# Latent attention with rotary keys, then a top-6 routed mixture of experts

A Trainium2 kernel in raw Bass, and a series of changes to it. Each change is traced through the code, then its result is given.

The kernel runs as a sequence of blocks, each with one hand-written program for every engine that it uses, ordered by explicit semaphores. `attention` forms scores and weighted latents per head with the tensor engine, while the scalar engine takes exponentials and GPSIMD computes the low part of each probability. `mixture` projects 16 token tiles, picks six experts per token in the three tile ranges of `GROUP`, scatters rows to DRAM and runs shared and routed experts through double-buffered PSUM banks. `combine` loads six ranked rows per token into eight `got` buffers, adds them with their weights into `x` and stores each tile. `Chain` makes an engine wait for its own previous instruction, and credits added at the start of `mixture` let the first trips pass their waits.

## The inputs

The reference program's inputs, by name, type and shape:

~~~text
L0_attn_x: float32 [1, 2048, 256]
L0_attn_q_a_w: float32 [682, 256]
L0_attn_q_a_ln: float32 [682]
L0_attn_q_b_w: float32 [2048, 682]
L0_attn_kv_a_w: float32 [96, 256]
L0_attn_kv_a_ln: float32 [32]
L0_attn_kv_b_w: float32 [3072, 32]
L0_attn_o_w: float32 [256, 2048]
L0_ffn_gate_w: float32 [256, 32]
L0_ffn_w_gate: float32 [32, 256, 176]
L0_ffn_w_up: float32 [32, 256, 176]
L0_ffn_w_down: float32 [32, 176, 256]
L0_ffn_sw_gate: float32 [256, 352]
L0_ffn_sw_up: float32 [256, 352]
L0_ffn_sw_down: float32 [352, 256]
L0_c: float32 [1, 256]
L0_wmod: float32 [256, 1536]
~~~

## The kernel

This version passes the check below. Parts that the changes do not touch are left out, as marked.

~~~python
from contextlib import ExitStack
import numpy as np
import concourse.bass as bass
from concourse import mybir
F32 = mybir.dt.float32
F32R = mybir.dt.float32r
F16 = mybir.dt.float16
I32 = mybir.dt.int32
U32 = mybir.dt.uint32
ALU = mybir.AluOpType
ACT = mybir.ActivationFunctionType
AX = mybir.AxisListType
ds = bass.ds
P = 128
S = 2048
D = 256
T = S // P
DK = D // P
H = 16
ROPE = 64
HALF = ROPE // 2
C = 32
QK = 128
V = 128
KA = ROPE + C
KS = KA + 1
QR = 682
RT = -(-QR // P)
RL = QR - (RT - 1) * P
HC = H * C
QC = 512
E = 32
TOPK = 6
GROUPS = 4
EPG = E // GROUPS
M = 176
MH = M // 2
RW = D + 1 + TOPK
WIN = DK * 2 * M
WOUT = 2 * D
SLOT_TILES = S * TOPK // P + E
STEPS_V = 4 * 4 + 2
MX = 2 * T
SCALE = float(1.0 / np.sqrt(np.float32(QK)))
STEPS = 32
P_SCALE = 2.0 ** 14
C_SCALE = 16.0
CP = 64
NB = 8
class Chain:
    def __init__(self, engine, semaphore):
        self.engine, self.semaphore, self.before, self.now = engine, semaphore, 0, 0
    def __call__(self, instruction):
        instruction.then_inc(self.semaphore, 1)
        self.now += 1
        self.engine.wait_ge(self.semaphore, self.before + self.now)
    def enter(self, i, each):
        self.start, self.each = self.before + self.now, each
        self.before, self.now = self.start + i * each, 0
    def leave(self, end, unit=1):
        assert self.now == self.each * unit, (self.now, self.each, unit)
        self.before, self.now = self.start + end * self.each, 0
def program(nc, a, out):
    top = ExitStack()
    with top:
        def sb(stack, name, cols, dt=F32, parts=P):
            return stack.enter_context(nc.sbuf_tensor(name, [parts, cols], dt))
# ... lines 68 to 75 left out
        slots_dram = nc.dram_tensor("expert_rows", [E * S + 4 * P, RW], F32, kind="Internal").ap()
        ranked_dram = nc.dram_tensor("ranked_out", [SLOT_TILES * P + TOPK * S, D], F32, kind="Internal").ap()
# ... lines 78 to 90 left out
def mods_and_weights(nc, a, x, ident, ones, mod, wov, hT, weff, c_hi, c_lo, cosq, sinq, k_hi, k_lo, cbar):
    st = ExitStack()
    with st:
        def sb(name, cols, dt=F32):
            return st.enter_context(nc.sbuf_tensor(name, [P, cols], dt))
        def pb(name, banks=1):
            return st.enter_context(nc.psum_tensor(name, [P, 512 * banks], F32))
        def sem(name):
            return st.enter_context(nc.semaphore(name))
# ... lines 100 to 168 left out
        NLW = 9
        @block.sync
        def _(sp):
            sp.sem_inc(a_mm, 2)
            sp.dma_start(ccol[:, 0:DK], a["c"]).then_inc(ld_mod, 16)
            sp.dma_start(x[:, :].rearrange("p (t d) -> p t d", t=T),
                         a["x"].rearrange("(t p) d -> p t d", p=P)).then_inc(ld_x, 16)
            sp.dma_start(wmod.rearrange("p (k n) -> p k n", k=DK),
                         a["wmod"].rearrange("(k p) n -> p k n", p=P)).then_inc(ld_mod, 16)
            sp.dma_start(wqaT[:, :].rearrange("p (k n) -> p k n", k=DK),
                         a["wqaT"].rearrange("(k p) n -> p k n", p=P)).then_inc(ld_w, 16)
            sp.dma_start(wkvT[:, :].rearrange("p (k n) -> p k n", k=DK),
                         a["wkvT"].rearrange("(k p) n -> p k n", p=P)).then_inc(ld_w, 16)
            sp.dma_start(lnkv[:, :], a["lnkv"]).then_inc(ld_w, 16)
            sp.dma_start(cosq[0:ROPE, :], a["cos"]).then_inc(ld_w, 16)
            sp.dma_start(sinq[0:ROPE, :], a["sin"]).then_inc(ld_w, 16)
            sp.dma_start(wqa[:, 0:(RT - 1) * D].rearrange("p (k n) -> p k n", n=D),
                         a["wqa"][0:(RT - 1) * P, :].rearrange("(k p) n -> p k n", p=P)).then_inc(ld_w, 16)
            sp.dma_start(wqa[0:RL, (RT - 1) * D:RT * D], a["wqa"][(RT - 1) * P:QR, :]).then_inc(ld_w, 16)
            sp.dma_start(lnq[:, :], a["lnq"]).then_inc(ld_w, 16)
            sp.dma_start(woT, a["woT"]).then_inc(ld_w, 16)
            sp.dma_start(wv, a["wv"]).then_inc(fold_ready, 16)
            sp.wait_ge(consts, 4)
            sp.dma_start(fold[ROPE:P, :].rearrange("p (h n) -> p h n", h=H)[:, :, ROPE:KA],
                         a["wk"].rearrange("p (h n) -> p h n", h=H)).then_inc(fold_ready, 16)
            with sp.Fori(0, H // 2) as trip_no:
                h = trip_no * 2
                for u in range(2):
                    sp.wait_ge(a_mm, h + u + 1)
                    sp.dma_start(wqb[:, u * QR:(u + 1) * QR],
                                 a["wqb"][:, ds((h + u) * QR, QR)]).then_inc(ld_qb[u], 16)
        @block.gpsimd
        def _(gp):
            step = Chain(gp, pool)
            step(gp.memset(ident[:, :], 0.0))
            step(gp.affine_select(out=ident[:, :], in_=ident[:, :], compare_op=ALU.not_equal, fill=1.0,
                                  base=0, pattern=[[-1, P]], channel_multiplier=1))
            step(gp.memset(ones[:, :], 1.0))
            step(gp.memset(k_hi[KA:KS, :].bitcast(F32), 1.0))
            step(gp.memset(k_lo[KA:KS, :].bitcast(F32), 0.0))
            step(gp.memset(fold[:, :], 0.0))
            step(gp.memset(caug[:, :], 0.0))
            step(gp.memset(caug[:, :].rearrange("p (t n) -> p t n", t=T)[:, :, C:C + 1], 1.0))
            step(gp.tensor_copy(fold[0:ROPE, :].rearrange("p (h n) -> p h n", h=H)[:, :, 0:ROPE],
                                ident[0:ROPE, 0:ROPE].rearrange("p (h n) -> p h n", h=1).to_broadcast([ROPE, H, ROPE])))
            gp.sem_inc(consts, 4)
        @block.scalar
        def _(act):
            act.wait_ge(ld_mod, 32)
            act.activation(ccol[:, DK:2 * DK], ccol[:, 0:DK], ACT.Exp, scale=-1.0).then_inc(exp_c, 1)
            act.wait_ge(var_ready, 1)
            act.activation(rstd[:, :], tmp16[:, 0:T], ACT.Sqrt).then_inc(rstd_ready, 1)
# ... lines 221 to 305 left out
            def keep_latent(n, u):
                v.wait_ge(kv_mm, n + 3)
                v.tensor_copy(ckv[:, ds(n * KA, KA)], pk[u][:, 0:KA]).then_inc(kv_ready, 1)
# ... lines 309 to 466 left out
def attention(nc, hT, weff, c_hi, c_lo, cosq, sinq, k_hi, k_lo, ident, a, routing, slots_dram, cbar):
    st = ExitStack()
    with st:
        def sb(name, cols, dt=F32):
            return st.enter_context(nc.sbuf_tensor(name, [P, cols], dt))
        def pb(name, cols=QC):
            return st.enter_context(nc.psum_tensor(name, [P, cols], F32))
        def sem(name):
            return st.enter_context(nc.semaphore(name))
# ... lines 476 to 525 left out
        def x_use(m, what):
            return 5 * m + 4 + [("turn", 0), ("project", 1), ("row", 0), ("row", 1), ("project", 0)].index(what)
        block = st.enter_context(nc.Block())
        @block.sync
        def _(sp):
            rows = slots_dram.rearrange("(n p r) d -> n p (r d)", p=P, r=4)
            sp.wait_ge(zero_rows, 4)
            with sp.Fori(0, E * S // (4 * P) + 1) as n:
                sp.dma_start(rows[ds(n, 1), :, :].rearrange("a p n -> (a p) n"), zeros[:, :]).then_inc(zeroed, 16)
            gate, lower, limits, numbers, tokens, own, regions = routing
            for k in range(DK):
                sp.dma_start(gate[:, k * E:(k + 1) * E], a["gate"][k * P:(k + 1) * P, :]).then_inc(zeroed, 16)
            for name, tensor in (("lower", lower), ("limits", limits), ("numbers", numbers), ("tokens", tokens), ("own", own),
                                 ("regions", regions)):
                sp.dma_start(tensor[:, :], a[name]).then_inc(zeroed, 16)
            sp.wait_ge(zeroed, 16 * (E * S // (4 * P) + 1 + DK + 6))
        @block.gpsimd
        def _(gp):
            gp.memset(prob_scale[:, :], float(np.log(P_SCALE))).then_inc(zero_rows, 1)
            gp.wait_ge(zero_rows, 1)
            for u in range(2):
                gp.memset(q_lo[u][KA:KS, :].bitcast(F32), 0.0).then_inc(zero_rows, 1)
                gp.wait_ge(zero_rows, u + 2)
            gp.memset(zeros[:, :], 0.0).then_inc(zero_rows, 1)
            with gp.Fori(0, H) as h:
                for s in range(STEPS):
                    n = h * STEPS + s
                    gp.wait_ge(p_ready, n + 3)
                    gp.wait_ge(o_mm, n + 1)
                    gp.tensor_tensor(prob_lo[s % NB][:, :], prob[s % 2][:, :], prob_hi[s % NB][:, :],
                                     ALU.subtract).then_inc(lo_ready, 1)
        @block.scalar
        def _(act):
            w3 = weff[:, :].rearrange("p (k n) -> p k n", k=DK)
            def copy_wq(h):
                act.copy(wq[:, :].rearrange("p (k n) -> p k n", k=DK), w3[:, :, ds(h * KA, KA)]).then_inc(wq_ready, 1)
            def head(h, more=True):
                for s in range(STEPS):
                    n = h * STEPS + s
                    act.wait_ge(s_mm, n + 1)
                    act.wait_ge(lo_ready, n + 1)
                    act.wait_ge(o_mm, n + 1)
                    act.activation(prob[s % 2][:, :], p_s[s % 2][:, :], ACT.Exp, bias=prob_scale[:, :],
                                   scale=SCALE)
                    act.activation(prob_hi[s % NB][:, :], p_s[s % 2][:, :], ACT.Exp, bias=prob_scale[:, :],
                                   scale=SCALE).then_inc(p_ready, 1)
                    if s == 9 and more:
                        act.wait_ge(x_mm, x_use(2 * h, ("project", 1)) + 1)
                        copy_wq(h + 1)
            act.preload_act_table(ACT.Exp)
            copy_wq(0)
            with act.Fori(0, H - 1) as h:
                head(h)
            head(H - 1, more=False)
        @block.vector
        def _(v):
            step = Chain(v, vec)
            def project(m, c, half, use):
                tok = slice((2 * half + c) * QC, (2 * half + c + 1) * QC)
# ... lines 585 to 603 left out
            def row(c, half, use):
                v.wait_ge(x_mm, use + 1)
                v.tensor_copy(q_hi[half][KA:KS, c * QC:(c + 1) * QC], p_x[0:1, :]).then_inc(x_used, 1)
            def copy_out(m):
                v.wait_ge(o_mm, 16 * m + 16 + NB)
                v.tensor_copy(att_t[:, :], p_o[:, :]).then_inc(o_copied, 1)
# ... lines 610 to 618 left out
            def half_head(h, half, first=False, more=True, after=True):
                m = 2 * h + half
                for g in range(4):
                    if g == 0 and not first:
                        copy_out(m - 1)
                    for todo in plan(g, first, more, after):
# ... lines 625 to 656 left out
            turn(1, H - 1, 5 * 2 * H - 1)
        @block.tensor
        def _(pe):
            for s, n in ((x_used, 1), (q_ready, 1), (max_used, 2), (p_ready, 2), (lo_ready, 2), (o_mm, NB), (o_copied, 1)):
# ... lines 661 to 683 left out
            def turn(m, use):
# ... lines 685 to 688 left out
                last.then_inc(x_mm, 1)
            def scores(part, kt, m, half, rows_use):
                if part == 0:
                    if kt == 0:
                        pe.wait_ge(x_used, rows_use + 2)
                    pe.wait_ge(p_ready, 16 * m + kt + 1)
                keys = slice(kt * P, (kt + 1) * P)
                kk, qq = ((k_hi, q_hi), (k_hi, q_lo), (k_lo, q_hi))[part]
                for j in range(2):
                    last = pe.matmul(p_s[kt % 2][:, j * QC:(j + 1) * QC], kk[0:KS, keys],
                                     qq[half][0:KS, j * QC:(j + 1) * QC], start=(part == 0), stop=(part == 2))
                if part == 2:
                    last.then_inc(s_mm, 1)
            def weigh(kt, m):
                pe.wait_ge(lo_ready, 16 * m + kt + 3)
                if kt == 0:
                    pe.wait_ge(o_copied, m + 1)
                for part, (cc, pp) in enumerate(((c_hi, prob_hi[kt % NB]), (c_lo, prob_hi[kt % NB]),
                                                 (c_hi, prob_lo[kt % NB]))):
                    for j in range(2):
                        last = pe.matmul(p_o[j * CP:(j + 1) * CP, :], cc[:, kt * CP:(kt + 1) * CP],
                                         pp[:, j * QC:(j + 1) * QC], start=(kt == 0 and part == 0),
                                         stop=(kt == 15 and part == 2))
                last.then_inc(o_mm, 1)
            def half_head(h, half, first=False, more=True, after=True):
                m = 2 * h + half
                for g in range(4):
                    at = plan(g, first, more, after)
                    for slot in range(12):
                        kt, part = 4 * g + 2 + slot // 3, slot % 3
                        if kt < 16:
                            scores(part, kt, m, half, None)
                        elif more:
                            scores(part, kt - 16, m + 1, 1 - half, x_use(m, ("row", 1)))
                        for what in at[slot]:
                            kind, c = what
# ... lines 725 to 735 left out
                        weigh(kt, m)
            pe.wait_ge(zero_rows, 3)
            for c in range(2):
                project(c, 0, 0, c)
            for n in range(MX):
                maximum(n, 0, 0)
            for c in range(2):
                row(c, 0, 2 + c)
            for kt in range(2):
                for part in range(3):
                    scores(part, kt, 0, 0, 3)
            project(0, 0, 1, 4)
            half_head(0, 0, first=True)
            half_head(0, 1)
            with nc.Fori(1, H - 1, engines=[pe.engine], hint_back_edge=True) as h:
                half_head(h, 0)
                half_head(h, 1)
            half_head(H - 1, 0, after=False)
            half_head(H - 1, 1, more=False, after=False)
            turn(2 * H - 1, 5 * 2 * H - 1)
def ffn(nc, a, x, ident, mod, wov, cbar, routing, slots_dram, ranked_dram, out):
    outer = ExitStack()
    with outer:
        weight = outer.enter_context(nc.sbuf_tensor("weight", [P, T * 8], F32))
        mixture(nc, a, x, ident, mod, wov, cbar, routing, weight, slots_dram, ranked_dram)
        combine(nc, x, weight, ranked_dram, out)
def mixture(nc, a, x, ident, mod, wov, cbar, routing, weight, slots_dram, ranked_dram):
    st = ExitStack()
    with st:
        def sb(name, cols, dt=F32, parts=P):
            return st.enter_context(nc.sbuf_tensor(name, [parts, cols], dt))
        def pb(name):
            return st.enter_context(nc.psum_tensor(name, [P, 512], F32))
        def sem(name):
            return st.enter_context(nc.semaphore(name))
        U = 8
        UNITS = 2 * T
        PADG = 16
        PADE = E + 8
        GROUP = ((0, 2), (2, 8), (8, 16))
        gate, lower, limits, numbers, tokens, own, regions = routing
        ones = sb("ones2", P)
        chosen_before = [regions] + [sb(f"chosen_before{n}", E) for n in range(len(GROUP))]
        ws = [sb("ws0", WIN + WOUT), sb("ws1", WIN + WOUT)]
        ctb = [sb("ctb0", HC), sb("ctb1", HC)]
        stats = sb("stats2", T * 6)
        mv = sb("mv2", T * 2)
        rstd = sb("rstd2", T)
        mcol = sb("mcol", 2 * DK)
        hall = sb("hall", T * RW)
        h2T = sb("h2T", T * D)
        sc = sb("sc", T * E)
        tmp = sb("tmp", T * E)
        chosen = sb("chosen", T * E)
        val = sb("val", T * E)
        vtop = sb("vtop", T * 8)
        slot = sb("slot", T * 8, U32)
        gpad = sb("gpad", T * PADG)
        gtop = sb("gtop", T * 8)
        gkey = sb("gkey", T * 8)
        grep = sb("grep", T * PADG)
        gmask = sb("gmask", T * GROUPS)
        gpen = sb("gpen", T * GROUPS)
        epad = sb("epad", T * PADE)
        etop = sb("etop", T * 8)
        ekey = sb("ekey", T * 8)
        erep = sb("erep", T * PADE)
        picked = sb("picked", E)
        ntiles = sb("ntiles", E)
        scan = [sb("scan0", E), sb("scan1", E)]
        texp = sb("texp", E)
        tcol = sb("tcol", 4)
        spread = sb("spread", 2 * P)
        own_slot = sb("own_slot", SLOT_TILES)
        tile_row = sb("tile_row", SLOT_TILES, I32, parts=1)
        tile_expert = sb("tile_expert", SLOT_TILES, I32, parts=1)
# ... lines 812 to 815 left out
        w = [sb(f"w{n}", WIN + WOUT) for n in range(U)]
        later = sb("later", TOPK)
        count = sb("count", 2)
        dest = [sb(f"dest{n}", 1, U32) for n in range(U)]
# ... lines 820 to 831 left out
        pads = sem("pads3")
        pool = sem("pool3")
        vec = sem("vec3")
        col_mm = sem("col_mm3")
# ... lines 836 to 845 left out
        l_mm = sem("l_mm3")
        sc_ready = sem("sc_ready3")
        chosen_ready = sem("chosen_ready3")
        before_ready = sem("before_ready3")
# ... lines 850 to 853 left out
        tables = sem("tables3")
        slots_ready = sem("slots_ready3")
        scattered = sem("scattered3")
        folded = sem("folded3")
# ... lines 858 to 876 left out
        ranked = [sem(f"ranked{n}") for n in range(U)]
        block = st.enter_context(nc.Block())
        END = len(GROUP) - 1
        CREDIT = {r_mm: U, r_used: 2, g_mm: 2, hid_ready: 2, h_mm: 2, h_used: 2, y_mm: U, y_ready: 2}
        t3 = lambda z, n=E: z[:, :].rearrange("p (t n) -> p t n", n=n)
        @block.sync
        def _(sp):
            for s, n in CREDIT.items():
                sp.sem_inc(s, n)
            for n in range(2):
                sp.dma_start(ws[n][:, :], a["experts"][E + n, :, :]).then_inc(ld_ws, 16)
            def load_weights(i, u):
                e = sp.value_load(tile_expert[0:1, ds(i + u, 1)], min_val=0, max_val=E - 1)
                sp.wait_ge(y_mm, i + u + 1)
                sp.dma_start(w[u][:, :], a["experts"][ds(e, 1), :, :].rearrange("a p n -> (a p) n")).then_inc(w_ld[u], 16)
            def load_rows(i, u, first=False):
                r = sp.value_load(tile_row[0:1, ds(i + u, 1)], min_val=0, max_val=E * S)
                if not first:
                    sp.wait_ge(y_ready, i + u - U + 3)
                sp.dma_start(rows[u][:, :], slots_dram[ds(r, P), :]).then_inc(row_ld[u], 16)
            sp.wait_ge(tables, 2)
            for u in range(U):
                load_weights(0, u)
            sp.wait_ge(scattered, 16 * TOPK * T)
            for u in range(U):
                load_rows(0, u, first=True)
            with sp.Fori(1, SLOT_TILES // U) as trip_no:
                i = trip_no * U
                for u in range(U):
                    load_weights(i, u)
                    load_rows(i, u)
        @block.gpsimd
        def _(gp):
            step = Chain(gp, pool)
            step(gp.memset(ones[:, :], 1.0))
            step(gp.memset(gpad[:, :].rearrange("p (t n) -> p t n", t=T)[:, :, GROUPS:8], -1.0))
            step(gp.memset(gpad[:, :].rearrange("p (t n) -> p t n", t=T)[:, :, 8:PADG], 2.0))
            step(gp.memset(gkey[:, :], 2.0))
            step(gp.memset(ekey[:, :], 2.0))
            gp.memset(epad[:, :].rearrange("p (t n) -> p t n", t=T)[:, :, E:PADE], 2.0).then_inc(pads, 1)
            gp.wait_ge(pads, 1)
            gp.tensor_copy(t3(hall, RW)[:, :, D], tokens[:, :]).then_inc(pads, 1)
            gp.wait_ge(pads, 2)
            gp.wait_ge(ld_ws, 32)
            for n in range(2):
                down = ws[n][0:MH, WIN:WIN + WOUT].rearrange("p (k d) -> p k d", k=2)
                gate_b = mod[0:MH, 5 * D:6 * D].rearrange("p (k d) -> p k d", k=1).to_broadcast([MH, 2, D])
                gp.tensor_tensor(down, down, gate_b, ALU.mult).then_inc(folded, 1)
            for g, (first, last) in enumerate(GROUP):
                gp.wait_ge(slots_ready, g + 1)
                for t in range(first, last):
                    for j in range(TOPK):
                        gp.indirect_dma_start(
                            out=slots_dram[0:E * S, :],
                            out_offset=bass.IndirectOffsetOnAxis(ap=slot[:, t * 8 + j:t * 8 + j + 1], axis=0),
                            in_=hall[:, t * RW:(t + 1) * RW], in_offset=None).then_inc(scattered, 16)
            with gp.Fori(0, SLOT_TILES // U) as trip_no:
                for u in range(U):
                    gp.wait_ge(y_ready, trip_no * U + u + 3)
                    gp.sem_inc(issued, 1)
                    gp.indirect_dma_start(
                        out=ranked_dram, out_offset=bass.IndirectOffsetOnAxis(ap=dest[u][:, :], axis=0),
                        in_=y[u][:, :], in_offset=None).then_inc(ranked[u], 16)
            for s in ranked:
                gp.wait_ge(s, 16 * SLOT_TILES // U)
        @block.scalar
        def _(act):
            def copy_turned(t):
                act.wait_ge(ct_mm, t + 1)
                if t >= 2:
                    act.wait_ge(att_mm, t - 1)
                act.copy(ctb[t % 2][:, :], p_ct[t % 2][:, :]).then_inc(ct_ready, 1)
            def modulate(dst, src, done):
                for k in range(DK):
                    last = act.activation(dst[:, k * P:(k + 1) * P], src[:, k * P:(k + 1) * P], ACT.Identity,
                                          bias=mcol[:, DK + k:DK + k + 1], scale=mcol[:, k:k + 1])
                last.then_inc(done, 1)
            act.wait_ge(col_ready, 1)
            for t in range(2):
                copy_turned(t)
            for t in range(T + 2):
# ... lines 958 to 962 left out
                if t < T:
                    act.wait_ge(var_ready, t + 1)
                    act.activation(rstd[:, t:t + 1], rstd[:, t:t + 1], ACT.Sqrt).then_inc(root_ready, 1)
                for g, (first, last) in enumerate(GROUP):
                    if last + 1 == t:
                        cols = slice(first * E, last * E)
                        act.wait_ge(l_mm, last)
                        act.activation(sc[:, cols], p_l[:, cols], ACT.Exp, scale=-1.0).then_inc(sc_ready, 1)
            act.preload_act_table(ACT.Silu)
            def shared_silu(n):
# ... lines 973 to 1016 left out
        def _(v):
            step = Chain(v, vec)
            def token_tile(t):
                xt = x[:, t * D:(t + 1) * D]
                v.wait_ge(att_mm, t + 1)
                v.tensor_tensor(xt, p_y[t % 2][:, 0:D], xt, ALU.add).then_inc(x_used, 1)
                v.wait_ge(x_used, t + 1)
                step(v.bn_stats(stats[:, t * 6:(t + 1) * 6], xt))
# ... lines 1025 to 1033 left out
            def scores(g):
                first, last = GROUP[g]
                n = last - first
                cols = slice(first * E, last * E)
                v.wait_ge(sc_ready, g + 1)
                step(v.tensor_scalar(sc[:, cols], sc[:, cols], 1.0, None, ALU.add))
                step(v.reciprocal(sc[:, cols], sc[:, cols]))
# ... lines 1041 to 1052 left out
            def inside_groups(g):
                first, last = GROUP[g]
                n = last - first
                cols = slice(first * E, last * E)
# ... lines 1057 to 1064 left out
            def best_experts(g):
                first, last = GROUP[g]
                tiles = range(first, last)
                for t in tiles:
                    done = v.max(etop[:, t * 8:(t + 1) * 8], epad[:, t * PADE:t * PADE + E])
                step(done)
                step(v.tensor_copy(t3(ekey, 8)[:, first:last, 0:TOPK], t3(etop, 8)[:, first:last, 0:TOPK]))
                for t in tiles:
                    done = v.match_replace(erep[:, t * PADE:(t + 1) * PADE], ekey[:, t * 8:(t + 1) * 8],
                                           epad[:, t * PADE:(t + 1) * PADE], -5.0)
                step(done)
                v.tensor_scalar(t3(chosen)[:, first:last], t3(erep, PADE)[:, first:last, 0:E], -5.0, None,
                                ALU.is_equal).then_inc(chosen_ready, 1)
                v.wait_ge(chosen_ready, g + 1)
            def count_group(g):
                first, last = GROUP[g]
                n = last - first
                cols = slice(first * E, last * E)
# ... lines 1083 to 1091 left out
            def place(g):
                first, last = GROUP[g]
                cols = slice(first * E, last * E)
                v.wait_ge(pos_mm, g + 1)
                step(v.scalar_tensor_tensor(out=val[:, cols], in0=p_pos[:, cols], scalar=1.0, in1=chosen[:, cols],
                                            op0=ALU.add, op1=ALU.mult))
                for t in range(first, last):
                    done = v.max(vtop[:, t * 8:(t + 1) * 8], val[:, t * E:(t + 1) * E])
                step(done)
                top = t3(vtop, 8)[:, first:last, 0:TOPK]
                step(v.tensor_scalar(t3(hall, RW)[:, first:last, D + 1:RW], top, -1.0, None, ALU.add))
                v.tensor_scalar(t3(slot, 8)[:, first:last, 0:TOPK], top, -1.0, None, ALU.add).then_inc(slots_ready, 1)
            def tile_table():
                v.wait_ge(cnt_mm, 1)
# ... lines 1106 to 1109 left out
                src = ntiles
                for i, d in enumerate((1, 2, 4, 8, 16)):
                    dst = scan[i % 2]
                    step(v.tensor_copy(dst[:, 0:d], src[:, 0:d]))
# ... lines 1114 to 1132 left out
            def weigh_tokens(j):
                if j < 0:
# ... lines 1135 to 1137 left out
                    step(v.tensor_tensor(t3(wn), t3(wn), wsum[:, :].rearrange("p (t n) -> p t n", n=1).to_broadcast([P, T, E]),
                                         ALU.mult))
                    return
                step(v.tensor_tensor(t3(pick), t3(val), t3(vtop, 8)[:, :, j:j + 1].to_broadcast([P, T, E]), ALU.is_equal))
                step(v.tensor_tensor(pick[:, :], pick[:, :], wn[:, :], ALU.mult))
                step(v.tensor_reduce(t3(weight, 8)[:, :, j], t3(pick), AX.X, ALU.add))
            v.wait_ge(col_mm, 1)
            v.tensor_copy(mcol[:, :], p_y[0][:, :].rearrange("p (n c) -> p n c", n=4)[:, :, 0]).then_inc(col_ready, 1)
            v.wait_ge(pads, 1)
            for t in range(T + 1):
                if t >= 1:
                    normalize(t - 1)
                if t < T:
                    token_tile(t)
                for g in range(len(GROUP) - 1):
                    if t == GROUP[g][1] + 1:
                        choose(g)
                        count_group(g)
                    if t == GROUP[g][1] + 2:
                        place(g)
            def shared_hid(n):
# ... lines 1159 to 1162 left out
            for n in range(2):
                shared_hid(n)
            for n in range(UNITS):
                if n + 2 < UNITS:
                    shared_hid(n + 2)
                if n == 0:
# ... lines 1169 to 1183 left out
                if n % 2 == 1:
                    t = n // 2
                    v.wait_ge(sd_mm, n + 1)
                    v.tensor_tensor(x[:, t * D:(t + 1) * D], p_y[t % 2][:, 0:D], x[:, t * D:(t + 1) * D],
                                    ALU.add).then_inc(s_added, 1)
                if n % 2 == 0 and 12 <= n < 12 + 2 * (TOPK + 1):
                    weigh_tokens((n - 14) // 2)
            def silu(n, u):
# ... lines 1192 to 1214 left out
                silu(n, n)
            routed_tiles(0, again=False)
            start = step.now
            with v.Fori(1, SLOT_TILES // U - 1) as trip_no:
                step.before, step.now = start + (trip_no - 1) * 3 * U, 0
                routed_tiles(trip_no * U)
                assert step.now == 3 * U
            step.before, step.now = start + (SLOT_TILES // U - 2) * 3 * U, 0
            routed_tiles(SLOT_TILES - U, left=U)
        @block.tensor
        def _(pe):
            def turn_att(t):
                if t >= 2:
                    pe.wait_ge(ct_ready, t - 1)
                for g in range(4):
                    last = pe.transpose(p_ct[t % 2][:, g * P:(g + 1) * P],
                                        cbar[:, t * HC + g * P:t * HC + (g + 1) * P], ident[:, :])
                last.then_inc(ct_mm, 1)
            def project(t):
                pe.wait_ge(ct_ready, t + 1)
                if t >= 2:
                    pe.wait_ge(x_used, t - 1)
                for g in range(4):
                    last = pe.matmul(p_y[t % 2][:, 0:D], ctb[t % 2][:, g * P:(g + 1) * P], wov[:, g * D:(g + 1) * D],
                                     start=(g == 0), stop=(g == 3))
                last.then_inc(att_mm, 1)
            def turn_h(t):
                pe.wait_ge(h_ready, t + 1)
                if t >= 2:
                    pe.wait_ge(t_ready, t - 1)
                for k in range(DK):
                    last = pe.transpose(p_t[t % 2][:, k * P:(k + 1) * P], hall[:, t * RW + k * P:t * RW + (k + 1) * P],
                                        ident[:, :])
                last.then_inc(t_mm, 1)
            def logits(t):
                pe.wait_ge(t_ready, t + 1)
                for g in range(1, len(GROUP)):
                    if t == GROUP[g][0]:
                        pe.wait_ge(sc_ready, g)
                for k in range(DK):
                    last = pe.matmul(p_l[:, t * E:(t + 1) * E], h2T[:, t * D + k * P:t * D + (k + 1) * P],
                                     gate[:, k * E:(k + 1) * E], start=(k == 0), stop=(k == DK - 1))
                last.then_inc(l_mm, 1)
            def positions(g):
                first, last = GROUP[g]
                n = last - first
                pe.wait_ge(pads, 1)
                pe.wait_ge(chosen_ready, g + 1)
                if g:
                    pe.wait_ge(before_ready, g)
                    pe.wait_ge(slots_ready, g)
                wide = lambda z, m: z.rearrange("p (t e) -> p t e", t=1).to_broadcast([P, m, E])
                pe.matmul(p_pos[:, first * E:last * E], lower[:, :], chosen[:, first * E:last * E], start=True, stop=False,
                          skip_group_check=True)
                for i in range(n - 1):
                    pe.matmul(p_pos[:, (first + i + 1) * E:last * E].rearrange("p (t e) -> p t e", e=E), ones[:, :],
                              wide(chosen[:, (first + i) * E:(first + i + 1) * E], n - 1 - i), start=False, stop=False,
                              skip_group_check=True)
                pe.matmul(p_pos[:, first * E:last * E].rearrange("p (t e) -> p t e", e=E), ones[:, :],
                          wide(chosen_before[g][:, :], n), start=False, stop=True,
                          skip_group_check=True).then_inc(pos_mm, 1)
            def count_chosen():
                pe.wait_ge(before_ready, len(GROUP))
                pe.wait_ge(sc_ready, len(GROUP))
                pe.matmul(p_l[:, 0:E], ones[:, :], chosen_before[len(GROUP)][:, :], start=True,
                          stop=True).then_inc(cnt_mm, 1)
            def spread_table():
                pe.wait_ge(spread_ready, 1)
                pe.matmul(p_l[:, 0:2 * P], ones[:, :], spread[:, :], start=True, stop=True).then_inc(spread_mm, 1)
            for n, part in enumerate((4, 4, 3, 3)):
                c = part * D + n % 2 * P
                last = pe.transpose(p_y[0][:, n * P:(n + 1) * P], mod[:, c:c + P], ident[:, :])
            last.then_inc(col_mm, 1)
            for t in range(2):
                turn_att(t)
            pe.wait_ge(col_ready, 1)
            for t in range(T + 2):
                if t < T:
                    project(t)
                if t >= 2:
                    logits(t - 2)
                if 1 <= t <= T:
                    turn_h(t - 1)
                if t + 2 < T:
                    turn_att(t + 2)
                for g in range(len(GROUP) - 1):
                    if t == GROUP[g][1] + 2:
                        positions(g)
            def shared_gate(n):
# ... lines 1304 to 1331 left out
            pe.wait_ge(x_used, T)
            for n in range(UNITS):
                shared_turn(n)
                if n + 2 < UNITS:
                    shared_gate(n + 2)
                shared_down(n)
# ... lines 1338 to 1363 left out
            def down(n, u):
                pe.wait_ge(h_used, n + 3)
                pe.wait_ge(y_ready, n + 1)
                for k in range(2):
                    last = pe.matmul(p_y[u % 2][:, 0:D], hidT[u % 2][:, k * P:(k + 1) * P],
                                     w[u % U][0:MH, WIN + k * D:WIN + (k + 1) * D], start=(k == 0), stop=(k == 1))
                last.then_inc(y_mm, 1)
            def trip(i, u, ring, left=U):
                n = i + u
                turn_hidden(n, u)
                if left >= 3:
                    turn_rows(n + 3, u + 3, ring + (16 if u + 3 >= U else 0))
                if left >= 2:
                    gate_up(n + 2, u + 2, ring + (16 if u + 2 >= U else 0))
                down(n, u)
            pe.wait_ge(tables, 2)
            pe.wait_ge(s_added, T)
            turn_rows(0, 0, 16)
            for n in range(2):
                gate_up(n, n, 16)
                turn_rows(n + 1, n + 1, 16)
            with pe.Fori(0, (SLOT_TILES - U) // U) as trip_no:
                i = trip_no * U
                for u in range(U):
                    trip(i, u, i * (16 // U) + 16)
            for u in range(U):
                trip(SLOT_TILES - U, u, 16 * (SLOT_TILES // U), U - 1 - u)
def combine(nc, x, weight, ranked_dram, out):
    st = ExitStack()
    with st:
        def sb(name, cols, dt=F32):
            return st.enter_context(nc.sbuf_tensor(name, [P, cols], dt))
        def sem(name):
            return st.enter_context(nc.semaphore(name))
        B = 8
        got = [sb(f"got{n}", TOPK * D) for n in range(B)]
        loaded = [sem(f"loaded{n}") for n in range(B)]
        done = [sem(f"done5{n}") for n in range(B)]
        written = sem("written5")
        vec = sem("vec5")
        ours = range(T)
        block = st.enter_context(nc.Block())
        @block.sync
        def _(sp):
            ranks = ranked_dram[SLOT_TILES * P:SLOT_TILES * P + TOPK * S, :].rearrange("(j t p) d -> t p j d", j=TOPK, p=P)
            for t in range(T):
                if t >= B:
                    sp.wait_ge(done[t % B], 1)
                sp.dma_start(got[t % B][:, :].rearrange("p (j d) -> p j d", j=TOPK), ranks[t, :, :, :]).then_inc(loaded[t % B], 16)
        @block.scalar
        def _(act):
            for t in range(T):
                act.wait_ge(done[t % B], t // B + 1)
                act.dma_start(out[t * P:(t + 1) * P, :], x[:, t * D:(t + 1) * D]).then_inc(written, 16)
            act.wait_ge(written, 16 * T)
        @block.vector
        def _(v):
            step = Chain(v, vec)
            for t in ours:
                xt = x[:, t * D:(t + 1) * D]
                v.wait_ge(loaded[t % B], 16 * (t // B + 1))
                for j in range(TOPK):
                    sum_j = v.scalar_tensor_tensor(out=xt, in0=got[t % B][:, j * D:(j + 1) * D],
                                                   scalar=weight[:, t * 8 + j:t * 8 + j + 1], in1=xt, op0=ALU.mult, op1=ALU.add)
                    if j < TOPK - 1:
                        step(sum_j)
                sum_j.then_inc(done[t % B], 1)
def kernel(**inputs):
    import concourse.bacc as bacc
    from concourse.bass_utils import run_bass_kernel_spmd
    given = {n: np.asarray(v) for n, v in inputs.items()}
    f32 = np.float32
    pairs = np.concatenate([np.arange(0, ROPE, 2), np.arange(1, ROPE, 2)])
    qb = given["L0_attn_q_b_w"].reshape(H, QK, QR)
    qb = np.concatenate([qb[:, QK - ROPE:][:, pairs], qb[:, :QK - ROPE]], axis=1)
    kva = given["L0_attn_kv_a_w"]
    kva = np.concatenate([kva[C:][pairs], kva[:C]], axis=0)
    kvb = given["L0_attn_kv_b_w"].reshape(H, QK - ROPE + V, C)
    lnq = np.zeros((RT * P,), f32)
    lnq[:QR] = given["L0_attn_q_a_ln"]
    inv = (f32(1.0) / (f32(128000.0) ** (np.arange(0, ROPE, 2, dtype=f32) / f32(ROPE)))).astype(f32)
    angle = (inv[:, None] * np.arange(S, dtype=f32)[None, :]).astype(f32).astype(np.float64)
    cos, sin = np.cos(angle).astype(f32), np.sin(angle).astype(f32)
    sw_gate, sw_up, sw_down = (given[f"L0_ffn_sw_{n}"] for n in ("gate", "up", "down"))
    w_in = np.concatenate([given["L0_ffn_w_gate"], given["L0_ffn_w_up"]], axis=2)
    shared_in = np.stack([np.concatenate([sw_gate[:, i * M:(i + 1) * M], sw_up[:, i * M:(i + 1) * M]], axis=1)
                          for i in range(2)])
    w_in = np.concatenate([w_in, shared_in]).reshape(E + 2, DK, P, 2 * M).transpose(0, 2, 1, 3).reshape(E + 2, P, WIN)
    w_down = np.concatenate([given["L0_ffn_w_down"], sw_down.reshape(2, M, D)])
    w_out = np.zeros((E + 2, P, WOUT), f32)
    w_out[:, :MH] = w_down.reshape(E + 2, 2, MH, D).transpose(0, 2, 1, 3).reshape(E + 2, MH, WOUT)
    arrays = {
        "x": given["L0_attn_x"].reshape(S, D),
        "c": given["L0_c"].reshape(DK, P).T,
        "wmod": given["L0_wmod"],
        "wqaT": given["L0_attn_q_a_w"].T,
        "wqa": given["L0_attn_q_a_w"],
        "lnq": lnq.reshape(RT, P).T,
        "wqb": qb.transpose(1, 0, 2).reshape(P, H * QR),
        "wkvT": kva.T,
        "lnkv": np.broadcast_to(given["L0_attn_kv_a_ln"], (P, C)),
        "wk": kvb[:, :QK - ROPE].transpose(1, 0, 2).reshape(QK - ROPE, H * C),
        "wv": kvb[:, QK - ROPE:].transpose(1, 0, 2).reshape(V, H * C),
        "woT": given["L0_attn_o_w"].T.reshape(H, V, D).transpose(1, 0, 2).reshape(V, H * D),
        "cos": np.concatenate([cos, cos]),
        "sin": np.concatenate([sin, -sin]),
        "gate": given["L0_ffn_gate_w"],
        "experts": np.concatenate([w_in, w_out], axis=2),
        "lower": np.triu(np.ones((P, P), f32), 1),
        "own": np.arange(SLOT_TILES * P, dtype=f32).reshape(SLOT_TILES, P).T,
        "tokens": (SLOT_TILES * P + np.arange(S, dtype=f32)).reshape(T, P).T,
        "regions": np.broadcast_to(np.arange(E, dtype=f32) * (S // P), (P, E)),
        "limits": np.broadcast_to((np.arange(E, dtype=f32)[:, None] * S + np.arange(T, dtype=f32) * P).reshape(-1), (P, E * T)),
        "numbers": np.arange(SLOT_TILES, dtype=f32)[:, None],
    }
    nc = bacc.Bacc("TRN2", target_bir_lowering=False, num_devices=1)
    feed, aps = {}, {}
    for name, array in arrays.items():
        array = np.ascontiguousarray(array)
        feed[f"in_{name}"] = array
        aps[name] = nc.dram_tensor(f"in_{name}", array.shape, mybir.dt.from_np(array.dtype), kind="ExternalInput").ap()
    out = nc.dram_tensor("out", [S, D], F32, kind="ExternalOutput").ap()
    program(nc, aps, out)
    result = run_bass_kernel_spmd(nc, [feed], core_ids=[0])
    return result.results[0]["out"].reshape(1, S, D)
~~~

## The check

Each version is built for the chip and then run in the instruction-level simulator with its race detector on. The run must end, and the outputs must be finite and agree with the reference within bounds. A version can fail by a data race (a PSUM bank conflict among them), a semaphore race, a deadlock, NaN or inf, wrong values, a read of memory that it has not written, or a refusal by the build. The simulator fills memory that was never written with NaN and refuses most reads of bytes that still belong to an earlier tile.

## Change 1, to the kernel above

~~~diff
--- before.py
+++ after.py
@@ -1398,28 +1398,27 @@
         B = 8
         got = [sb(f"got{n}", TOPK * D) for n in range(B)]
         loaded = [sem(f"loaded{n}") for n in range(B)]
-        done = [sem(f"done5{n}") for n in range(B)]
+        done = sem("done5")
         written = sem("written5")
         vec = sem("vec5")
-        ours = range(T)
         block = st.enter_context(nc.Block())
         @block.sync
         def _(sp):
             ranks = ranked_dram[SLOT_TILES * P:SLOT_TILES * P + TOPK * S, :].rearrange("(j t p) d -> t p j d", j=TOPK, p=P)
             for t in range(T):
                 if t >= B:
-                    sp.wait_ge(done[t % B], 1)
+                    sp.wait_ge(done, t - B + 1)
                 sp.dma_start(got[t % B][:, :].rearrange("p (j d) -> p j d", j=TOPK), ranks[t, :, :, :]).then_inc(loaded[t % B], 16)
         @block.scalar
         def _(act):
             for t in range(T):
-                act.wait_ge(done[t % B], t // B + 1)
+                act.wait_ge(done, t + 1)
                 act.dma_start(out[t * P:(t + 1) * P, :], x[:, t * D:(t + 1) * D]).then_inc(written, 16)
             act.wait_ge(written, 16 * T)
         @block.vector
         def _(v):
             step = Chain(v, vec)
-            for t in ours:
+            for t in range(T):
                 xt = x[:, t * D:(t + 1) * D]
                 v.wait_ge(loaded[t % B], 16 * (t // B + 1))
                 for j in range(TOPK):
@@ -1427,7 +1426,7 @@
                                                    scalar=weight[:, t * 8 + j:t * 8 + j + 1], in1=xt, op0=ALU.mult, op1=ALU.add)
                     if j < TOPK - 1:
                         step(sum_j)
-                sum_j.then_inc(done[t % B], 1)
+                sum_j.then_inc(done, 1)
 def kernel(**inputs):
     import concourse.bacc as bacc
     from concourse.bass_utils import run_bass_kernel_spmd
~~~

In `combine`, the change replaces the eight semaphores `done[n]` by one semaphore `done`, which the vector block raises once per tile and the sync and scalar blocks await by running count. Two things are to be checked: whether `done` at `t - B + 1` means that `got[t % B]` has been fully read before its reload, and whether `done` at `t + 1` means that tile `t` of `x` is final before its store.

Both awaited counts come from one line, `sum_j.then_inc(done, 1)`, on the sixth add of each tile. The vector loop takes t = 0 to 15 in order, and the Trainium skill's PSUM page gives VectorE a strict FIFO queue and updates that fire on completion. Count k therefore covers tiles 0 to k - 1. The previous user of `got[t % B]` is tile t - B, the (t - B + 1)th. Its first five adds are each awaited through `step(sum_j)`, and the sixth raises `done`. Sync asks for 1 to 8 at t = 8 to 15, so each reload follows all six reads.

Tile t of `x` is written in this block only by those six adds, and count t + 1 marks the sixth. Scalar asks for 1 to 16, and 16 increments exist. `loaded` keeps one semaphore per buffer, so loads in flight do not mix counts. The vector block waits only on `vec` and `loaded[t % B]`, and a load waits only on a tile eight earlier, so no circle forms.

Verdict: it passes the check.

Result: the version passed the check.

## Change 2, to the kernel above

~~~diff
--- before.py
+++ after.py
@@ -1262,7 +1262,6 @@
                 pe.wait_ge(chosen_ready, g + 1)
                 if g:
                     pe.wait_ge(before_ready, g)
-                    pe.wait_ge(slots_ready, g)
                 wide = lambda z, m: z.rearrange("p (t e) -> p t e", t=1).to_broadcast([P, m, E])
                 pe.matmul(p_pos[:, first * E:last * E], lower[:, :], chosen[:, first * E:last * E], start=True, stop=False,
                           skip_group_check=True)
@@ -1401,7 +1400,10 @@
         done = [sem(f"done5{n}") for n in range(B)]
         written = sem("written5")
         vec = sem("vec5")
-        ours = range(T)
+        pool = sem("pool5")
+        scaled = sem("scaled5")
+        ours = [t for t in range(T) if t % 8 not in (1, 4, 6)]
+        theirs = [t for t in range(T) if t % 8 in (1, 4, 6)]
         block = st.enter_context(nc.Block())
         @block.sync
         def _(sp):
@@ -1412,9 +1414,16 @@
                 sp.dma_start(got[t % B][:, :].rearrange("p (j d) -> p j d", j=TOPK), ranks[t, :, :, :]).then_inc(loaded[t % B], 16)
         @block.scalar
         def _(act):
-            for t in range(T):
-                act.wait_ge(done[t % B], t // B + 1)
-                act.dma_start(out[t * P:(t + 1) * P, :], x[:, t * D:(t + 1) * D]).then_inc(written, 16)
+            for t in range(T + 2):
+                if t in theirs:
+                    act.wait_ge(loaded[t % B], 16 * (t // B + 1))
+                    for j in range(TOPK):
+                        part = got[t % B][:, j * D:(j + 1) * D]
+                        last = act.activation(part, part, ACT.Copy, scale=weight[:, t * 8 + j:t * 8 + j + 1])
+                    last.then_inc(scaled, 1)
+                if t >= 2:
+                    act.wait_ge(done[(t - 2) % B], (t - 2) // B + 1)
+                    act.dma_start(out[(t - 2) * P:(t - 1) * P, :], x[:, (t - 2) * D:(t - 1) * D]).then_inc(written, 16)
             act.wait_ge(written, 16 * T)
         @block.vector
         def _(v):
@@ -1428,6 +1437,17 @@
                     if j < TOPK - 1:
                         step(sum_j)
                 sum_j.then_inc(done[t % B], 1)
+        @block.gpsimd
+        def _(gp):
+            step = Chain(gp, pool)
+            for n, t in enumerate(theirs):
+                g = got[t % B]
+                xt = x[:, t * D:(t + 1) * D]
+                gp.wait_ge(scaled, n + 1)
+                step(gp.tensor_tensor(g[:, 0:3 * D], g[:, 0:3 * D], g[:, 3 * D:6 * D], ALU.add))
+                step(gp.tensor_tensor(xt, xt, g[:, 0:D], ALU.add))
+                step(gp.tensor_tensor(xt, xt, g[:, D:2 * D], ALU.add))
+                gp.tensor_tensor(xt, xt, g[:, 2 * D:3 * D], ALU.add).then_inc(done[t % B], 1)
 def kernel(**inputs):
     import concourse.bacc as bacc
     from concourse.bass_utils import run_bass_kernel_spmd
~~~

The change drops the `slots_ready` wait from `positions` and, in `combine`, gives the tiles in `theirs` to the scalar engine for scaling and GPSIMD for summing. Two things are to be checked: whether `place(g - 1)` has finished reading `p_pos` before `positions(g)` writes it, and whether `loaded`, `scaled` and `done` order the scaling of `got[t % B]`, its sums, its reload and the store of `x`.

`place(0)` reads `p_pos` in a `scalar_tensor_tensor` wrapped in `step`, so the vector block waits for that read before going on. It stands at t = 4, and `choose(1)` at t = 9. `place(1)` stands at t = 10, and group 2 is chosen after the token loop. `positions(g)` keeps `pe.wait_ge(chosen_ready, g + 1)`, a count that `best_experts(g)` raises, so `place(g - 1)` has already read the bank.

In `combine`, `theirs` is 1, 4, 6, 9, 12, 14. Scalar awaits `loaded[t % B]`, scales six parts in place and raises `scaled` on the last; the Trainium skill's PSUM page gives ScalarE a strict FIFO queue. GPSIMD awaits n + 1, folds parts 3 to 5 onto 0 to 2, and adds three sums into `xt`, with `step` between; the last add raises `done[t % B]`.

Each `done[r]` gets two counts from a single engine. Sync reloads on the first, and scalar stores tile t - 2 on its own. Load 9, needed by scalar at t = 9, waits for tile 1, scaled at t = 1. Sixteen stores bring `written` to 256.

Verdict: it passes the check.

Result: the version passed the check.

## Change 3, to the kernel above

~~~diff
--- before.py
+++ after.py
@@ -1262,7 +1262,6 @@
                 pe.wait_ge(chosen_ready, g + 1)
                 if g:
                     pe.wait_ge(before_ready, g)
-                    pe.wait_ge(slots_ready, g)
                 wide = lambda z, m: z.rearrange("p (t e) -> p t e", t=1).to_broadcast([P, m, E])
                 pe.matmul(p_pos[:, first * E:last * E], lower[:, :], chosen[:, first * E:last * E], start=True, stop=False,
                           skip_group_check=True)
~~~

The change removes from `positions` the wait on `slots_ready` for every group after the first, keeping the waits on `pads`, `chosen_ready` and `before_ready`. Two things are to be checked: whether `place(g - 1)` has finished reading `p_pos` before the matmuls of `positions(g)` write that bank, and whether `chosen` and `chosen_before[g]` are complete when those matmuls read them.

The printed reader of `p_pos` is the `scalar_tensor_tensor` in `place`. It is wrapped in `step`, so the vector block does not go on until the read has completed. `place(0)` stands at t = 4 of the vector's token loop and `choose(1)` at t = 9. `place(1)` stands at t = 10, while group 2 is outside `range(len(GROUP) - 1)` and is chosen after that loop. `positions(g)` keeps `pe.wait_ge(chosen_ready, g + 1)`. `best_experts(g)` raises that count once per group, so reaching g + 1 means that the vector block has passed `place(g - 1)` and its awaited read. The matmuls of group g thus find the whole bank without a reader, although they write other columns than `place(g - 1)` read.

The increment of `chosen_ready` sits on the `tensor_scalar` that writes `chosen[:, first * E:last * E]`, so the columns of group g are complete. `pe.wait_ge(before_ready, g)` stays in front of the use of `chosen_before[g]`, and for g = 0 that table is `regions`, loaded in `attention`. `pads` at 1 follows the awaited memset of `ones`. Both operands are ordered without `slots_ready`.

Verdict: it passes the check.

Result: the version passed the check.
